# A change to a kernel

A Trainium2 kernel in raw Bass. Each change is traced through the code before it is run; then its result is given, and at the end why.

## The inputs

From the reference program:

~~~python
kernel_name = 'mk_xattn_ffn_d2_seqx_r8_9327f2'
~~~

The reference program's inputs, by name, type and shape:

~~~text
x: float32 [128, 64, 128]
ctx_1024: float32 [128, 64, 128]
L0_xattn_Wq: float32 [128, 128]
L0_xattn_bq: float32 [128]
L0_xattn_Wo: float32 [128, 128]
L0_xattn_bo: float32 [128]
L0_ffn_centroids: float32 [64, 128]
L0_ffn_expert_biases: float32 [64]
L0_ffn_Ws_up: float32 [128, 64]
L0_ffn_Ws_down: float32 [64, 128]
L0_ffn_W_up: float32 [64, 128, 64]
L0_ffn_W_down: float32 [64, 64, 128]
L1_xattn_Wq: float32 [128, 128]
L1_xattn_bq: float32 [128]
L1_xattn_Wk: float32 [128, 128]
L1_xattn_bk: float32 [128]
L1_xattn_Wv: float32 [128, 128]
L1_xattn_bv: float32 [128]
L1_xattn_Wo: float32 [128, 128]
L1_xattn_bo: float32 [128]
L1_ffn_weight: float32 [128, 128]
L1_ffn_ln_gamma: float32 [128]
L1_ffn_ln_beta: float32 [128]
~~~

## The kernel

This version passes the check below. Parts that the changes do not touch are left out, as marked.

~~~python
from contextlib import ExitStack
import numpy as np
import concourse.bass as bass
from concourse import mybir
F32 = mybir.dt.float32
F32R = mybir.dt.float32r
BF16 = mybir.dt.bfloat16
F16 = mybir.dt.float16
I32 = mybir.dt.int32
ALU = mybir.AluOpType
ACT = mybir.ActivationFunctionType
AX = mybir.AxisListType
P = 128
S = 64
D = 128
TILES = 64
H = 16
HD = D // H
# ... lines 19 to 27 left out
def at_least(eng, sem, value):
    if isinstance(value, int) and value <= 0:
        return
    eng.wait_ge(sem, value)
def wait_apart(eng, sem, value, idle):
    at_least(eng, sem, value)
    if not isinstance(value, int):
        eng.sem_inc(idle, 1)
def pipeline(eng, count, lag, unroll, step, looped=None):
    first = -(-lag // unroll) * unroll
# ... lines 38 to 45 left out
def live(t, lag, count):
    return not isinstance(t, int) or 0 <= t - lag < count
def in_order(stages, count):
    def step(t, r):
        for stage, lag in stages:
# ... lines 51 to 53 left out
def attention(nc, cst, dram, x, ctxT, x_res, raw, held, norms, routing, sem, n_tiles=TILES):
# ... lines 55 to 58 left out
    with ExitStack() as mem:
# ... lines 60 to 64 left out
        mv = sb("a_mv", [P, 2, 2])
        ve = sb("a_ve", [P, 2, 1])
        rstd = sb("a_rstd", [P, 2, 1])
# ... lines 68 to 103 left out
        stats = sem("a_stats_done")
        mean_var = sem("a_mean_var")
        rstd_done = sem("a_rstd_done")
        normed = sem("a_normed")
        biased = sem("a_biased")
# ... lines 109 to 127 left out
        preset = sem("a_preset")
# ... lines 129 to 131 left out
        idle = {e: sem(f"a_idle_{e}") for e in ("dve", "sp", "pool")}
# ... lines 133 to 142 left out
        w_turned = sem("s_w_turned")
        w_out = sem("s_w_out")
# ... lines 145 to 151 left out
        first = [(cst["ident"][:], dram["ident"]), (cst["Wq"][:], dram["Wq"]), (cst["bqc"][:], dram["bq"].unsqueeze(1))]
# ... lines 153 to 162 left out
        with nc.Block() as block:
            @block.sync
            def _(sp):
# ... lines 166 to 206 left out
            def _(dve):
# ... lines 208 to 222 left out
                def shift(t, r):
                    at_least(dve, maxed, t + 1)
                    at_least(dve, p_turned, 2 * (t - 1))
                    nc.vector.tensor_tensor(prob[:, r % 2].rearrange("p (g h) k -> p g h k", h=4), ps,
                                            by_group(mx[:, r % 2, :]).unsqueeze(3).to_broadcast([P, 4, 4, S]),
                                            ALU.subtract).then_inc(shifted, 1)
                def invert_sum(t, r):
                    at_least(dve, weighed, t + 1)
                    nc.vector.reciprocal(rden[:, r % 2, :], po[:, :, 8]).then_inc(recip, 1)
# ... lines 232 to 275 left out
                    nc.vector.tensor_scalar(cst["beta"][:], p_beta, 1.0 / (D * D), None, ALU.mult).then_inc(w_chain, 1)
                    dve.wait_ge(w_chain, 2)
                    nc.vector.tensor_scalar(wrec[:], cst["beta"][:], 1e-5, None, ALU.add).then_inc(w_chain, 1)
# ... lines 279 to 283 left out
                    nc.vector.tensor_scalar(cst["wt"][:], wt_raw, wabs[:], 1.5 * 2 ** 23, ALU.mult, ALU.add).then_inc(w_chain, 1)
                def weight_upper():
                    dve.wait_ge(w_chain, 5)
                    nc.vector.tensor_scalar(cst["wt"][:], cst["wt"][:], 1.5 * 2 ** 23, 1.0, ALU.subtract, ALU.min).then_inc(w_chain, 1)
                def weight_lower():
                    dve.wait_ge(w_chain, 6)
                    nc.vector.tensor_scalar(cst["wt"][:], cst["wt"][:], -1.0, None, ALU.max)
                late = {4: weight_sums, 5: weight_mean, 6: weight_inverse, 7: weight_round, 8: weight_upper, 9: weight_lower}
                def step(t, r):
                    if isinstance(t, int) and t == 3:
                        dve.wait_ge(bias_made, 1)
                        nc.vector.tensor_copy(cst["boe"][:], ppT[:, 0, :])
                        nc.vector.tensor_copy(cst["centT"][:], ppT[:, 1, 0:E]).then_inc(bias_out, 1)
                    turn(t, r)
                    if isinstance(t, int) and t == 0:
                        dve.wait_ge(first_landed, 16 * len(first))
# ... lines 300 to 304 left out
                    if isinstance(t, int) and t == 5:
                        dve.wait_ge(o_bias_made, 1)
                        nc.vector.tensor_copy(braw[:, 2:4, :], p_bias.unsqueeze(1).to_broadcast([3, 2, D])).then_inc(o_bias_out, 1)
# ... lines 308 to 313 left out
                nc.vector.memset(cst["mhalf"][:], -0.5).then_inc(preset_dve, 1)
# ... lines 315 to 321 left out
            def _(pool):
                nc.gpsimd.memset(raw[:, :, E // 2 * P:], 0.0).then_inc(raw_padded, 1)
                nc.gpsimd.memset(vx[:], 0.0).then_inc(preset, 1)
                pool.wait_ge(preset, 1)
                for d in range(2):
                    nc.gpsimd.memset(vx[64 * d:64 * d + 64, :, :, :, d, 8], 1.0).then_inc(preset, 1)
                pool.wait_ge(preset, 3)
                def expand(t, k):
                    at_least(pool, qk_out, t + 1)
                    at_least(pool, scored, t - 1)
                    nc.gpsimd.tensor_tensor(kx[:, k], qkT[:, k, 1].unsqueeze(2).to_broadcast([P, 2, 4, S]),
                                            cst["hmask"][:].unsqueeze(1).unsqueeze(3).to_broadcast([P, 2, 4, S]),
                                            ALU.mult).then_inc(keys, 1)
                def low_part(t, k):
                    cols = bass.ds((t // 4 - peeled // 4) * piece, piece)
                    wait_apart(pool, high, t + 2 * k + 2, idle["pool"])
                    nc.gpsimd.tensor_tensor(cst[("wul", "wdl")[k]][:, cols], raw[:, k, cols],
                                            cst[("wuh", "wdh")[k]][:, cols].bitcast(F32), ALU.subtract).then_inc(raw_read, 1)
                def step(t, r):
                    if isinstance(t, int) and t == 0:
                        pool.wait_ge(preset_dve, 1)
                    if isinstance(t, int) and t == 2:
                        pool.wait_ge(second_landed, 16 * len(second))
                    if isinstance(t, int) and t == 5:
# ... lines 346 to 353 stand in the diff
                        norms.scale(pool, 0, idle["pool"])
                    if not isinstance(t, int) and r % 2 == 1:
                        low_part(t - r, r // 2)
# ... lines 357 to 360 left out
                    if isinstance(t, int) and t == looped + 6:
                        routing.fourth_powers(pool, nc.gpsimd, "pool", 0, (1,))
                    if isinstance(t, int) and t == looped + 7:
# ... lines 364 to 381 stand in the diff
                        routing.gates_of(pool, nc.gpsimd, "pool", 0)
                def part(level):
                    return cst["ident"][0:3, level:level + 1]
                def bias_high():
                    pool.wait_ge(tables_landed, 16 * len(tables))
                    pool.wait_ge(o_bias_out, 1)
                    nc.gpsimd.tensor_scalar(braw[:, 0:2, :], braw[:, 0:2, :], float(S), None, ALU.mult).then_inc(parts, 1)
# ... lines 389 to 393 left out
                def bias_first():
                    nc.gpsimd.tensor_scalar(cst["bias3"][0:3], bpart[:], part(0), None, ALU.mult).then_inc(parts, 1)
# ... lines 396 to 400 left out
                def bias_add():
                    pool.wait_ge(parts, 6)
                    nc.gpsimd.tensor_scalar(bpart[:], bpart[:], part(1), None, ALU.mult).then_inc(parts, 1)
                def bias_add_on():
                    pool.wait_ge(parts, 7)
                    nc.gpsimd.tensor_tensor(cst["bias3"][0:3], cst["bias3"][0:3], bpart[:], ALU.add).then_inc(parts, 1)
                def bias_low():
                    pool.wait_ge(parts, 8)
                    nc.gpsimd.tensor_scalar(bpart[:], braw, part(2), None, ALU.mult).then_inc(parts, 1)
                def bias_low_on():
                    pool.wait_ge(parts, 9)
                    nc.gpsimd.tensor_tensor(cst["bias3"][0:3], cst["bias3"][0:3], bpart[:], ALU.add).then_inc(parts, 1)
# ... lines 413 to 418 left out
            def _(act):
# ... lines 420 to 426 left out
                act.wait_ge(first_landed, 16 * len(first))
                def probs_out(t, r):
                    at_least(act, p_turned, 2 * t + 1)
                    at_least(act, weighed, t - 1)
                    nc.scalar.copy(pT[:, r % 2, 0:4], ppT[:, 0:4, :]).then_inc(p_out, 1)
                def probs_out_on(t, r):
                    at_least(act, p_turned, 2 * t + 2)
                    nc.scalar.copy(pT[:, r % 2, 4:8], ppT[:, 4:8, :]).then_inc(p_out, 1)
                def turned_copy(t, r):
                    at_least(act, turned, t + 1)
                    at_least(act, projected, t - 3)
                    nc.scalar.copy(xcT[:, r % 4, 0, :], pt_in).then_inc(turned_out, 1)
# ... lines 439 to 462 left out
                def exponent(t, r):
                    at_least(act, shifted, t + 1)
                    nc.scalar.activation(prob[:, r % 2], prob[:, r % 2], ACT.Exp).then_inc(exped, 1)
                act.sem_inc(high, peeled)
                def high_part(t, k):
# ... lines 468 to 471 left out
                    cols = bass.ds(((t - k) // 4 - peeled // 4) * piece + (k % 2) * (piece // 2), piece // 2)
# ... lines 473 to 485 left out
            def _(pe):
# ... lines 487 to 524 left out
                    nc.tensor.transpose(pt_in, xn[:, r % 2, :], cst["ident"][:]).then_inc(turned, 1)
                def turn_o(t, r):
                    at_least(pe, scaled, t + 1)
                    nc.tensor.transpose(po_turned, o[:, r % 2].rearrange("p h d -> p (h d)"), cst["ident"][:]).then_inc(o_turned, 1)
# ... lines 529 to 568 left out
                        nc.tensor.transpose(ppT[:, 1, 0:E], cent[:], cst["ident"][0:E, 0:E]).then_inc(bias_made, 1)
# ... lines 570 to 572 left out
                            ins = nc.tensor.transpose(ppT[:, 4 + k, :], w1[:, k, :], cst["ident"][:])
# ... lines 574 to 585 left out
class ChunkNorm:
# ... lines 587 to 590 left out
        self.mv = sb("r_mv", [P, 4, 2])
        self.ve = sb("r_ve", [P, 4])
        self.rstd = sb("r_rstd", [P, 4])
        self.xc = sb("r_xc", [P, 4, D])
        self.xn = sb("r_xn", [P, 4, D])
        self.stats = sem("r_stats")
        self.rstd_done = sem("r_rstd")
        self.centred = sem("r_centred")
        self.normed = sem("r_normed")
# ... lines 600 to 612 left out
    def roots(self, pool, half, c, idle):
        ops = self.nc.gpsimd
        wait_apart(pool, self.stats, 2 * c + 2, idle)
        ops.tensor_scalar(self.ve[:], self.mv[:, :, 1], 1e-5, None, ALU.add).then_inc(self.rstd_done, 1)
        wait_apart(pool, self.rstd_done, 2 * c + 1, idle)
        ops.tensor_tensor(self.rstd[:], self.ve[:], half[:].to_broadcast([P, 4]), ALU.pow).then_inc(self.rstd_done, 1)
# ... lines 619 to 622 left out
    def scale(self, pool, c, idle):
        ops = self.nc.gpsimd
        wait_apart(pool, self.rstd_done, 2 * c + 2, idle)
        wait_apart(pool, self.centred, c + 1, idle)
        ops.tensor_tensor(self.xn[:], self.xc[:], self.rstd[:].unsqueeze(2).to_broadcast([P, 4, D]), ALU.mult).then_inc(self.normed, 1)
class Routing:
    SPREAD = 4
    def __init__(self, nc, mem, sem, cst, raw, norms):
        self.nc, self.cst, self.norms = nc, cst, norms
# ... lines 632 to 641 left out
        self.xh = mem.enter_context(nc.sbuf_tensor("r_xh", [P, 3, 512], F32R))
        self.xl = mem.enter_context(nc.sbuf_tensor("r_xl", [P, 3, 512], F32R))
# ... lines 644 to 646 left out
        self.biased = carve([4, E])
        self.m8 = carve([4, TOP])
        self.rep = carve([4, E])
        self.chosen = carve([4, E])
# ... lines 651 to 674 left out
        self.summed = sem("r_summed")
# ... lines 676 to 682 left out
        self.stored = sem("r_stored")
        self.spread = [sem(f"r_spread{k}") for k in range(self.SPREAD)]
        self.idle = {e: sem(f"r_idle_{e}") for e in ("dve", "act", "pool", "sp", "pe")}
# ... lines 686 to 689 left out
            ins = self.nc.tensor.transpose(pt[:, j, :], self.norms.xn[:, j, :], self.cst["ident"][:])
# ... lines 691 to 693 left out
            ins = self.nc.tensor.transpose(pt[:, j, :], self.norms.xn[:, 2 * k + j, :], self.cst["ident"][:])
# ... lines 695 to 698 left out
        ins = self.nc.scalar.copy(self.xh[:, 0, 256 * k:256 * k + 256], pt[:, 0:2, :].rearrange("p j t -> p (j t)"))
# ... lines 700 to 719 left out
        self.nc.scalar.activation(self.th, pt_aff, ACT.Tanh, scale=0.125).then_inc(self.aff_out, 1)
# ... lines 721 to 733 left out
    def top_of(self, dve, c):
        wait_apart(dve, self.biased_done, c + 1, self.idle["dve"])
        for j in range(4):
            ins = self.nc.vector.max(out=self.m8[:, j, :], in_=self.biased[:, j, :])
        ins.then_inc(self.top, 1)
    def mark(self, dve, c, tiles):
        wait_apart(dve, self.top, c + 1, self.idle["dve"])
        for j in tiles:
            ins = self.nc.vector.match_replace(out=self.rep[:, j, :], in_to_replace=self.m8[:, j, :], in_values=self.biased[:, j, :],
                                               imm_value=-SENTINEL)
        if tiles[-1] == 3:
            ins.then_inc(self.marked, 1)
# ... lines 746 to 750 left out
        ins = self.nc.vector.reciprocal(self.gate[:, tile, :], self.den[:, tile, :])
        if tile == 3:
            ins.then_inc(self.inverted, 1)
    def weights(self, eng, ops, name, c):
# ... lines 755 to 759 left out
    def add_up(self, dve, c):
        wait_apart(dve, self.weighed, 2 * c + 2, self.idle["dve"])
        self.nc.vector.tensor_reduce(self.wsum, self.w_top, AX.X, ALU.add).then_inc(self.added_up, 1)
# ... lines 763 to 775 left out
            ins = self.nc.tensor.transpose(pt[0:E, j, :], self.cw[:, j, :], self.cst["ident"][:])
# ... lines 777 to 789 left out
def experts(nc, cst, x_res, norms, routing, entry, y_mean, y_rstd, sem, chunks=TILES // 4):
    GROUPS = (PAIRS + 1) // 2
# ... lines 792 to 795 left out
    with ExitStack() as mem:
# ... lines 797 to 808 left out
        py = psum("e_py", [P, 512])
        pt = psum("e_pt", [P, 4, P])
        pt_aff = pt[:, 0:2, :].rearrange("p a (b e) -> p (a b) e", e=E)
        xh, xl, gt, spread, stored = routing.xh, routing.xl, routing.gt, routing.spread, routing.stored
# ... lines 813 to 824 left out
        idle = {e: sem(f"e_idle_{e}") for e in ("dve", "act", "pool", "sp", "pe")}
# ... lines 826 to 843 left out
        with nc.Block() as block:
            @block.gpsimd
            def _(pool):
# ... lines 847 to 855 left out
                    nc.gpsimd.tensor_tensor(y_rstd[:, bass.ds(c * 4, 4)], y_ve[:, :, 0], cst["mhalf"][:].to_broadcast([P, 4]),
                                            ALU.pow).then_inc(y_rooted, 1)
# ... lines 858 to 860 left out
                def step(n, r, chunk):
# ... lines 862 to 874 left out
                    c, first = chunk(0), isinstance(n, int) and n < GROUPS
# ... lines 876 to 894 left out
            def _(sp):
# ... lines 896 to 914 left out
            def _(dve):
# ... lines 916 to 934 left out
                def step(n, r, chunk):
# ... lines 936 to 951 left out
                    c, first = chunk(0), isinstance(n, int) and n < GROUPS
# ... lines 953 to 988 left out
            def _(act):
# ... lines 990 to 992 left out
                def step(n, r, chunk):
                    i, k = r % GROUPS, r % 3
                    first = isinstance(n, int) and n < GROUPS
# ... lines 996 to 1026 left out
            def _(pe):
# ... lines 1028 to 1030 left out
                        ins = nc.tensor.transpose(pt[:, j, :], yT[:, j * P:(j + 1) * P], cst["ident"][:])
# ... lines 1032 to 1051 left out
                def step(n, r, chunk):
                    i = r % GROUPS
                    first = isinstance(n, int) and n < GROUPS
# ... lines 1055 to 1076 left out
def dft_tables():
# ... lines 1078 to 1085 left out
    cols = lambda m: rows(m).T
# ... lines 1087 to 1091 left out
class Entry:
    def __init__(self, nc, held, ctx, sem):
# ... lines 1094 to 1098 left out
        self.normed = sem("n_normed")
    def load(self, sp, n):
        sp.dma_start(self.cin[:, n % 4], self.ctx[2 * n:2 * n + 2].rearrange("a p d -> p a d")).then_inc(self.loaded[n % 4], 16)
    def norm_in(self, x_res, y_mean, y_rstd, n):
        for j in range(2):
            t = 2 * n + j
            ins = self.nc.vector.tensor_scalar(self.xn[:, n % 2, j], x_res[:, t, :], y_mean[:, t:t + 1], y_rstd[:, t:t + 1],
                                               ALU.subtract, ALU.mult)
        ins.then_inc(self.normed, 1)
def tail(nc, cst, entry, x_res, y_mean, y_rstd, xnT, amax, sem):
    N = TILES // 2
    STEPS = N + 14
    SLOTS = 8
    APART = 8
    DRAINED = N - 10
# ... lines 1114 to 1119 stand in the diff
            return mem.enter_context(nc.sbuf_tensor(name, shape, dt))
        def psum(name, shape):
            return mem.enter_context(nc.psum_tensor(name, shape, F32))
        xf = sb("l_xf", [P, 2, 2, 2, P])
        qkv = sb("l_qkv", [P, SLOTS, 2, 4, D])
        pp = sb("l_pp", [P, 2, 2, 2, D])
        sums = sb("l_sums", [P, 2, 2, G * H])
        rep = sb("l_rep", [P, 2, EXT])
        m8 = sb("l_m8", [P, 2, TOP])
        e = sb("l_e", [P, 2, S])
        w = sb("l_w", [P, 2, S])
        wsum = sb("l_wsum", [P, 2])
        wrec = sb("l_wrec", [P, 2])
        cT = sb("l_cT", [P, P])
        cf = sb("l_cf", [P, 2, 2, G, H])
# ... lines 1135 to 1137 left out
        mv = sb("l_mv", [P, 2, 2, 2])
        ve = sb("l_ve", [P, 2, 2])
        rstd = sb("l_rstd", [P, 2, 2])
# ... lines 1141 to 1146 left out
        pf = [psum(f"l_pf{i}", [P, 2, 2, P]) for i in range(2)]
        pq = psum("l_pq", [P, 2, 512])[:, :, 0:3 * D].rearrange("p j (c d) -> p j c d", d=D)
        po = psum("l_po", [P, 2, P])
        py = psum("l_py", [P, 2, D])
        pt = psum("l_pt", [P, 2, P])
        pd = psum("l_pd", [P, 4, P])
        pab, pw = pd[:, 0:2, :], pd[:, 0, :]
        ext = pd[:].rearrange("p j c -> p (j c)")[:, 2 * P:2 * P + 2 * EXT].rearrange("p (b d) -> p b d", b=2)
        loaded, normed = entry.loaded, entry.normed
# ... lines 1156 to 1159 left out
        products = sem("l_products")
        summed = sem("l_summed")
        preset = sem("l_preset")
        correlated = sem("l_correlated")
# ... lines 1164 to 1167 left out
        chosen = sem("l_chosen")
# ... lines 1169 to 1171 left out
        weights = sem("l_weights")
        w_turned = sem("l_w_turned")
        w_out = sem("l_w_out")
        c_transformed = sem("l_c_transformed")
        c_out = sem("l_c_out")
        mixed = sem("l_mixed")
# ... lines 1178 to 1181 left out
        stats = sem("l_stats")
# ... lines 1183 to 1191 left out
        def on(s, lag):
            return 0 <= s - lag < N
        def group(s, lag):
            return (s - lag) // 4 if s >= lag and (s - lag) % 4 == 0 and (s - lag) // 4 < N // 4 else None
# ... lines 1196 to 1200 left out
        with nc.Block() as block:
            @block.sync
            def _(sp):
                for n in range(4, N):
                    sp.wait_ge(transformed, n - 3)
                    entry.load(sp, n)
            @block.gpsimd
            def _(pool):
                for s in range(STEPS):
                    if on(s, 3):
                        n = s - 3
                        pool.wait_ge(q_out, 2 * n + 2)
                        at_least(pool, summed, n - 1)
                        nc.gpsimd.tensor_tensor(pp[:, n % 2], qkv[:, n % SLOTS, :, 1, :].unsqueeze(1).to_broadcast([P, 2, 2, D]),
                                                qkv[:, n % SLOTS, :, 0:4:2, :].rearrange("p j c d -> p c j d"),
                                                ALU.mult).then_inc(products, 1)
                    if on(s, 9):
                        n = s - 9
                        pool.wait_ge(c_out, n // 4 + 1)
# ... lines 1220 to 1227 stand in the diff
                                                ALU.pow).then_inc(rooted, 1)
                        pool.wait_ge(rooted, 2 * n + 1)
                        nc.gpsimd.tensor_tensor(offset[:, n % 2], neg[:, n % 2], rstd[:, n % 2], ALU.mult).then_inc(rooted, 1)
                    if s == 6:
                        pool.wait_ge(y_stats, 2)
                        nc.gpsimd.tensor_scalar(y_ve[:], y_mv[:, :, 1], 1e-5, None, ALU.add).then_inc(y_rooted, 1)
                        nc.gpsimd.tensor_tensor(y_mean[:, LAST], y_mv[:, :, 0], cst["ones"][:, 0:4], ALU.mult).then_inc(y_rooted, 1)
                        pool.wait_ge(y_rooted, 2)
                        nc.gpsimd.tensor_tensor(y_rstd[:, LAST], y_ve[:], cst["mhalf"][:].to_broadcast([P, 4]),
                                                ALU.pow).then_inc(y_rooted, 1)
            @block.vector
            def _(dve):
                def top_of(g):
                    dve.wait_ge(correlated, g + 1)
                    for b in range(2):
                        ins = nc.vector.max(out=m8[:, b, :], in_=ext[:, b, :])
                    ins.then_inc(top, 1)
                def shift(g):
                    dve.wait_ge(top, g + 1)
                    nc.vector.tensor_tensor(e[:], ext[:, :, 0:S], m8[:, :, TOP - DELAYS:TOP - DELAYS + 1].to_broadcast([P, 2, S]),
                                            ALU.subtract).then_inc(shifted, 1)
                def mark(g):
                    for b in range(2):
                        ins = nc.vector.match_replace(out=rep[:, b, :], in_to_replace=m8[:, b, :], in_values=ext[:, b, :],
                                                      imm_value=-SENTINEL)
                    ins.then_inc(marked, 1)
                def choose(g):
                    dve.wait_ge(marked, g + 1)
                    at_least(dve, w_turned, g)
                    nc.vector.tensor_tensor(w[:], rep[:, :, 0:S], ext[:, :, 0:S], ALU.not_equal).then_inc(chosen, 1)
                def keep(g):
                    dve.wait_ge(chosen, g + 1)
                    dve.wait_ge(exped, g + 1)
                    nc.vector.tensor_tensor(w[:], w[:], e[:], ALU.mult).then_inc(kept, 1)
                def add_up(g):
                    dve.wait_ge(kept, g + 1)
                    nc.vector.tensor_reduce(wsum[:], w[:], AX.X, ALU.add).then_inc(totalled, 1)
                def invert_sum(g):
                    dve.wait_ge(totalled, g + 1)
                    nc.vector.reciprocal(wrec[:], wsum[:]).then_inc(recip, 1)
                def scale(g):
                    dve.wait_ge(recip, g + 1)
                    nc.vector.tensor_tensor(w[:], w[:], wrec[:].unsqueeze(2).to_broadcast([P, 2, S]), ALU.mult).then_inc(weights, 1)
                def largest(n):
                    dve.wait_ge(z_out, n + 1)
                    nc.vector.tensor_reduce(amax[:, n:n + 1], xnT[:, 2 * n * P:2 * (n + 1) * P], AX.X, ALU.max,
                                            apply_absolute_value=True)
                def next_in(n):
                    if not 2 <= n < N:
                        return
                    if n == N - 2:
# ... lines 1279 to 1286 stand in the diff
                        shift(g)
                        mark(g)
                    if on(s, 11):
                        n = s - 11
                        dve.wait_ge(o_projected, n + 1)
# ... lines 1292 to 1297 stand in the diff
                        at_least(dve, rooted, 2 * n - 2)
                        for j in range(2):
                            ins = nc.vector.bn_stats(st[:, n % 2, j, :], x_res[:, 2 * n + j, :])
                        ins.then_inc(stats, 1)
                        dve.wait_ge(stats, 2 * n + 1)
                        for j in range(2):
                            ins = nc.vector.bn_aggr(mv[:, n % 2, j, :], st[:, n % 2, j, :])
                        ins.then_inc(stats, 1)
                        dve.wait_ge(stats, 2 * n + 2)
                        nc.vector.tensor_scalar(neg[:, n % 2], mv[:, n % 2, :, 0], -1.0, None, ALU.mult)
                        nc.vector.tensor_scalar(ve[:, n % 2], mv[:, n % 2, :, 1], 1e-3, None, ALU.add).then_inc(ready, 1)
                    if g is not None:
                        choose(g)
                        keep(g)
# ... lines 1312 to 1324 stand in the diff
                        nc.vector.tensor_scalar(xnT[:, 2 * n * P:2 * (n + 1) * P], pt[:].rearrange("p j t -> p (j t)"),
                                                cst["ln_gamma"][:], cst["ln_beta"][:], ALU.mult, ALU.add).then_inc(z_out, 1)
                        largest(n)
                    if on(s, 14) and s - 14 >= DRAINED:
                        largest(s - 14)
                    if s == 3:
                        dve.wait_ge(y_turned, 1)
                        nc.vector.tensor_tensor(x_res[:, LAST, :], x_res[:, LAST, :], pd[:], ALU.add).then_inc(y_added, 1)
                    if s == 4:
                        dve.wait_ge(y_added, 1)
                        nc.vector.memset(ext[:, :, S:], SENTINEL).then_inc(preset, 1)
# ... lines 1336 to 1344 left out
            def _(act):
                for s in range(STEPS):
                    g = group(s, 9)
                    if g is not None:
                        act.wait_ge(w_turned, g + 1)
                        at_least(act, c_transformed, g)
                        nc.scalar.copy(cT[:], pw).then_inc(w_out, 1)
                    if on(s, 1):
                        n = s - 1
# ... lines 1354 to 1372 stand in the diff
                        at_least(act, z_turned, n - 1)
                        for j in range(2):
                            ins = nc.scalar.activation(zn[:, n % 2, j, :], x_res[:, 2 * n + j, :], ACT.Identity,
                                                       bias=offset[:, n % 2, j:j + 1], scale=rstd[:, n % 2, j:j + 1])
                        ins.then_inc(z_normed, 1)
                    if on(s, 13) and s - 13 >= DRAINED:
                        n = s - 13
                        act.wait_ge(z_turned, n + 1)
                        nc.scalar.activation(xnT[:, 2 * n * P:2 * (n + 1) * P], pt[:], ACT.Identity,
                                             bias=cst["ln_beta"][:], scale=cst["ln_gamma"][:]).then_inc(z_out, 1)
                    if on(s, 2):
                        n = s - 2
                        at_least(act, mixed, n - SLOTS + 1)
                        at_least(act, products, n - SLOTS + 1)
                        for tiles in ((0, 1), (1, 2)) if n < APART else ((0, 2),):
                            some = slice(*tiles)
                            act.wait_ge(projected, 2 * n + tiles[1])
                            nc.scalar.copy(qkv[:, n % SLOTS, some, 1:4, :], pq[:, some])
                            nc.scalar.copy(qkv[S:, n % SLOTS, some, 0, :], pq[0:S, some, 1, :])
# ... lines 1392 to 1397 stand in the diff
                        pe.wait_ge(o_out, n + 1)
                        at_least(pe, added, n)
                        for j in range(2):
# ... lines 1401 to 1410 stand in the diff
                        pe.wait_ge(loaded[n % 4], 16 * (n // 4 + 1))
                        at_least(pe, f_out, n - 1)
                        for j in range(2):
                            for i, src in enumerate((xn[:, n % 2, j], cin[:, n % 4, j])):
                                ins = nc.tensor.matmul(pf[n % 2][:, j, i, :], src, cst["dft"][:, 0:P], start=True, stop=True)
                        ins.then_inc(transformed, 1)
                    if s == 1:
                        for j in range(4):
                            ins = nc.tensor.transpose(pd[:, j, :], entry.yT[:, j * P:(j + 1) * P], cst["ident"][:])
                        ins.then_inc(y_turned, 1)
                    if on(s, 10):
                        n = s - 10
                        pe.wait_ge(mixed, n + 1)
                        at_least(pe, o_out, n)
                        for j in range(2):
                            for i in range(2):
                                ins = nc.tensor.matmul(po[:, j, :], rr[:, n % 2, i, j, :], cst["idft_conv"][:, i * P:i * P + P],
                                                       start=(i == 0), stop=(i == 1))
# ... lines 1429 to 1445 stand in the diff
                        for j in range(2):
                            at_least(pe, q_out, 2 * n + j - 1 if n <= APART else 2 * n)
                            nc.tensor.matmul(pq[:, j, 0, :], xf[:, n % 2, j, 0, :], cst["w1T"][:, 0, :], start=True, stop=False)
                            nc.tensor.matmul(pq[:, j, 1:3, :], xf[:, n % 2, j, 1, :], cst["w1T"][:, 1:3, :], start=False, stop=False)
# ... lines 1450 to 1465 stand in the diff
    with ExitStack() as mem:
        def sb(name, shape, dt=F32):
# ... lines 1468 to 1470 left out
        gall = sb("t_gall", [P, 1])
        bound = sb("t_bound", [P, 2])
# ... lines 1473 to 1478 stand in the diff
        clipped_pool = sem("t_clipped_pool")
        multiplied = sem("t_multiplied")
        summed = sem("t_summed")
        stored = sem("t_stored")
        def columns(c):
            return xnT[:, c * 512:c * 512 + 512]
        with nc.Block() as block:
            @block.vector
            def _(dve):
                nc.vector.tensor_reduce(gcol[:], amax[:], AX.X, ALU.max).then_inc(chain, 1)
                dve.wait_ge(chain, 1)
                nc.vector.tensor_scalar(diag[:], cst["ident"][:], gcol[:], None, ALU.mult).then_inc(chain, 1)
                dve.wait_ge(across, 1)
                nc.vector.tensor_reduce(gall[:], pg[:, 0:P], AX.X, ALU.max).then_inc(chain, 1)
                dve.wait_ge(chain, 3)
                edge = float(np.float32(QB - 1e-5)) / QB
                nc.vector.tensor_scalar(bound[:, 0:1], gall[:], edge, None, ALU.mult)
                nc.vector.tensor_scalar(bound[:, 1:2], gall[:], -edge, None, ALU.mult).then_inc(chain, 1)
# ... lines 1497 to 1511 stand in the diff
                for c in range(CHUNKS):
                    if c not in BY_DVE:
# ... lines 1514 to 1543 stand in the diff
        "ident": np.eye(P, dtype=np.float32),
        "hmask": (np.kron(np.ones((4, 1)), np.kron(np.eye(4), np.ones((HD, 1)))) * float(HD) ** -0.5).astype(np.float32),
        "maskq": np.tile(np.where(r[:, None] > r[None, :], -BIG, 0.0).reshape(2, S // 2, S).transpose(1, 0, 2)[:, :, None],
                         (4, 1, 2, 1)).reshape(P, 2 * P).astype(np.float32),
        "maskk": np.tile(np.eye(S // 2), (4, 4)).astype(np.float32),
        **{k: v.astype(np.float32) for k, v in dft_tables().items()},
    }
def two_layers(nc, d, out):
    with ExitStack() as mem:
# ... lines 1553 to 1565 left out
        cst = {name: sb(name, shape, dt) for name, (shape, dt) in shapes.items()}
        x_res = sb("x_res", [P, TILES, D])
# ... lines 1568 to 1574 left out
        with ExitStack() as ffn:
# ... lines 1576 to 1578 left out
            norms = ChunkNorm(nc, ffn, sem)
            routing = Routing(nc, ffn, sem, cst, raw, norms)
            attention(nc, cst, d, x, d["ctxT"], x_res, raw, held, norms, routing, sem)
            experts(nc, cst, x_res, norms, routing, entry, y_mean, y_rstd, sem)
        xnT2 = sb("xnT2", [P, TILES * P])
        amax = sb("amax", [P, TILES // 2])
        tail(nc, cst, entry, x_res, y_mean, y_rstd, xnT2, amax, sem)
        ternary(nc, cst, x_res, xnT2, amax, out.rearrange(rows, p=2), sem)
# ... lines 1587 to 1613 left out
~~~

## The check

Each version is built for the chip and then run in the instruction-level simulator with its race detector on. The run must end, and the outputs must be finite and agree with the reference within bounds. A version can fail by a data race, a semaphore race, a deadlock, NaN or inf, wrong values, a read of memory that it has not written, or a refusal by the build. The simulator fills memory that was never written with NaN and refuses most reads of bytes that still belong to an earlier tile.

## Change 1, to the kernel above

~~~diff
--- before.py
+++ after.py
@@ -346,8 +346,20 @@
                         pool.wait_ge(bias_out, 1)
                     if live(t, 3, n_tiles):
                         expand(t - 3, (r - 3) % 2)
+                    if live(t, 0, n_tiles):
+                        at_least(pool, stats, 2 * t + 2)
+                        wait_apart(pool, normed, t - 1, idle["pool"])
+                        nc.gpsimd.tensor_scalar(ve[:, r % 2, :], mv[:, r % 2, 1:2], 1e-5, None, ALU.add).then_inc(rstd_done, 1)
+                        at_least(pool, rstd_done, 2 * t + 1)
+                        nc.gpsimd.tensor_tensor(rstd[:, r % 2, :], ve[:, r % 2, :], cst["mhalf"][:], ALU.pow).then_inc(rstd_done, 1)
+                    if live(t, 5, n_tiles):
+                        at_least(pool, normed, t - 4)
+                        nc.gpsimd.tensor_tensor(x_res[:, bass.ds(t - 5, 1), :], x_res[:, bass.ds(t - 5, 1), :],
+                                                cst["boe"][:].unsqueeze(1), ALU.add).then_inc(biased, 1)
                     if isinstance(t, int) and t in bias_parts:
                         bias_parts[t]()
+                    if isinstance(t, int) and t == 12:
+                        norms.roots(pool, cst["mhalf"], 0, idle["pool"])
                     if isinstance(t, int) and t == 13:
                         norms.centre(x_res, 0)
                     if isinstance(t, int) and t == 14:
@@ -364,18 +376,6 @@
                         routing.denominator(pool, nc.gpsimd, "pool", 0)
                     if isinstance(t, int) and t == looped + 8:
                         routing.low_part(pool, 0, 0)
-                    if live(t, 0, n_tiles):
-                        at_least(pool, stats, 2 * t + 2)
-                        wait_apart(pool, normed, t - 1, idle["pool"])
-                        nc.gpsimd.tensor_scalar(ve[:, r % 2, :], mv[:, r % 2, 1:2], 1e-5, None, ALU.add).then_inc(rstd_done, 1)
-                        at_least(pool, rstd_done, 2 * t + 1)
-                        nc.gpsimd.tensor_tensor(rstd[:, r % 2, :], ve[:, r % 2, :], cst["mhalf"][:], ALU.pow).then_inc(rstd_done, 1)
-                    if live(t, 5, n_tiles):
-                        at_least(pool, normed, t - 4)
-                        nc.gpsimd.tensor_tensor(x_res[:, bass.ds(t - 5, 1), :], x_res[:, bass.ds(t - 5, 1), :],
-                                                cst["boe"][:].unsqueeze(1), ALU.add).then_inc(biased, 1)
-                    if isinstance(t, int) and t == 12:
-                        norms.roots(pool, cst["mhalf"], 0, idle["pool"])
                     if isinstance(t, int) and t == looped + 13:
                         routing.weights(pool, nc.gpsimd, "pool", 0)
                     if isinstance(t, int) and t == looped + 15:
@@ -1114,6 +1114,8 @@
     G = 8
     EXT = S + TOP - DELAYS
     LAST = slice(TILES - 4, TILES)
+    LAST_GROUP = N // 4 - 1
+    CHAIN_STEP = N + 3
     cin, xn = entry.cin, entry.xn
     with ExitStack() as mem:
         def sb(name, shape, dt=F32):
@@ -1220,8 +1222,9 @@
                         at_least(pool, inverted, n - 1)
                         gated(n, 0)
                         gated(n, 1).then_inc(mixed, 1)
-                    if on(s, 11):
-                        n = s - 11
+                    lag = 11 if s <= CHAIN_STEP else 12
+                    if on(s, lag) and s != CHAIN_STEP + 1:
+                        n = s - lag
                         pool.wait_ge(ready, n + 1)
                         at_least(pool, z_normed, n - 1)
                         nc.gpsimd.tensor_tensor(rstd[:, n % 2], ve[:, n % 2], cst["mhalf"][:].to_broadcast([P, 2]),
@@ -1279,8 +1282,16 @@
                         dve.wait_ge(y_rooted, 3)
                     dve.wait_ge(transformed, n - 1)
                     entry.norm_in(x_res, y_mean, y_rstd, n)
+                def sum_up(n):
+                    dve.wait_ge(products, n + 1)
+                    at_least(dve, correlated, n // 4 - 1)
+                    cols = slice(2 * H * (n % 4), 2 * H * (n % 4) + 2 * H)
+                    nc.vector.tensor_reduce(sums[:, (n // 4) % 2, :, cols], pp[:, n % 2].rearrange("p c j (h d) -> p c (j h) d", d=HD),
+                                            AX.X, ALU.add).then_inc(summed, 1)
                 for s in range(STEPS):
                     g = group(s, 8)
+                    if g == LAST_GROUP:
+                        g = None
                     if g is not None:
                         next_in(s)
                         top_of(g)
@@ -1292,6 +1303,15 @@
                         nc.vector.tensor_tensor(x_res[:, 2 * n:2 * n + 2, :], x_res[:, 2 * n:2 * n + 2, :], py[:], ALU.add).then_inc(added, 1)
                     if g is None:
                         next_in(s)
+                    if s == CHAIN_STEP:
+                        top_of(LAST_GROUP)
+                        shift(LAST_GROUP)
+                        mark(LAST_GROUP)
+                        choose(LAST_GROUP)
+                        keep(LAST_GROUP)
+                        add_up(LAST_GROUP)
+                        invert_sum(LAST_GROUP)
+                        scale(LAST_GROUP)
                     if on(s, 11):
                         n = s - 11
                         dve.wait_ge(added, n + 1)
@@ -1312,13 +1332,10 @@
                         add_up(g)
                         invert_sum(g)
                         scale(g)
-                    if on(s, 4):
-                        n = s - 4
-                        dve.wait_ge(products, n + 1)
-                        at_least(dve, correlated, n // 4 - 1)
-                        cols = slice(2 * H * (n % 4), 2 * H * (n % 4) + 2 * H)
-                        nc.vector.tensor_reduce(sums[:, (n // 4) % 2, :, cols], pp[:, n % 2].rearrange("p c j (h d) -> p c (j h) d", d=HD),
-                                                AX.X, ALU.add).then_inc(summed, 1)
+                    if on(s, 4) and s != CHAIN_STEP:
+                        sum_up(s - 4)
+                    if s == CHAIN_STEP - 1:
+                        sum_up(N - 1)
                     if on(s, 13) and s - 13 < DRAINED:
                         n = s - 13
                         dve.wait_ge(z_turned, n + 1)
@@ -1354,19 +1371,27 @@
                         act.wait_ge(transformed, n + 1)
                         at_least(act, projected, 2 * (n - 1))
                         nc.scalar.copy(xf[:, n % 2], pf[n % 2][:]).then_inc(f_out, 1)
-                    k = group(s, 8)
-                    if k is not None:
+                    def exponent(k):
                         act.wait_ge(shifted, k + 1)
                         nc.scalar.activation(e[:], e[:], ACT.Exp).then_inc(exped, 1)
+                    def factors_out():
+                        act.wait_ge(c_transformed, g + 1)
+                        at_least(act, mixed, 4 * (g - 1))
+                        nc.scalar.copy(cf[:, g % 2].rearrange("p i t h -> p i (t h)"), pab).then_inc(c_out, 1)
+                    k = group(s, 8)
+                    if k is not None and k != LAST_GROUP:
+                        exponent(k)
+                    if g == LAST_GROUP:
+                        factors_out()
                     if on(s, 10):
                         n = s - 10
                         act.wait_ge(inverted, n + 1)
                         at_least(act, o_projected, n - 1)
                         nc.scalar.copy(oT[:, n % 2], po[:]).then_inc(o_out, 1)
-                    if g is not None:
-                        act.wait_ge(c_transformed, g + 1)
-                        at_least(act, mixed, 4 * (g - 1))
-                        nc.scalar.copy(cf[:, g % 2].rearrange("p i t h -> p i (t h)"), pab).then_inc(c_out, 1)
+                    if s == CHAIN_STEP:
+                        exponent(LAST_GROUP)
+                    if g is not None and g != LAST_GROUP:
+                        factors_out()
                     if on(s, 12):
                         n = s - 12
                         act.wait_ge(rooted, 2 * n + 2)
@@ -1392,6 +1417,29 @@
                             nc.scalar.copy(qkv[0:S, n % SLOTS, some, 0, :], pq[S:, some, 1, :]).then_inc(q_out, tiles[1] - tiles[0])
             @block.tensor
             def _(pe):
+                def correlate(k):
+                    pe.wait_ge(summed, 4 * (k + 1))
+                    at_least(pe, c_out, k)
+                    at_least(pe, chosen, k)
+                    if k == 0:
+                        pe.wait_ge(preset, 1)
+                    for i in range(2):
+                        ins = nc.tensor.matmul(ext[:, :, 0:S], sums[:, k % 2, i, :], cst["idft_corr"][:, i * P:i * P + P],
+                                               start=(i == 0), stop=(i == 1))
+                    ins.then_inc(correlated, 1)
+                def turn_weights(g):
+                    pe.wait_ge(weights, g + 1)
+                    at_least(pe, w_out, g)
+                    nc.tensor.transpose(pw, w[:].rearrange("p b d -> p (b d)"), cst["ident"][:]).then_inc(w_turned, 1)
+                def transform_weights(g):
+                    pe.wait_ge(w_out, g + 1)
+                    at_least(pe, c_out, g)
+                    for i in range(2):
+                        ins = nc.tensor.matmul(pab[:, i, :], cst["dft"][:, i * P:i * P + P], cT[:], start=True, stop=True)
+                    ins.then_inc(c_transformed, 1)
+                def stay_busy(count):
+                    for _ in range(count):
+                        nc.tensor.matmul(pf[0][:, 0, 0, :], cst["ident"][:], cst["ident"][:], start=True, stop=True)
                 for s in range(STEPS):
                     if on(s, 11):
                         n = s - 11
@@ -1401,10 +1449,13 @@
                             nc.tensor.matmul(py[:, j, :], oT[:, n % 2, j, :], cst["w1T"][:, 3, :], start=(j == 0), stop=False)
                         nc.tensor.matmul(py[:], cst["ones3"][:], cst["bias3"][:, 2:4, :], start=False, stop=True).then_inc(o_projected, 1)
                     g = group(s, 9)
+                    if s == CHAIN_STEP:
+                        correlate(LAST_GROUP)
+                    if g == LAST_GROUP:
+                        transform_weights(g)
+                        g = None
                     if g is not None:
-                        pe.wait_ge(weights, g + 1)
-                        at_least(pe, w_out, g)
-                        nc.tensor.transpose(pw, w[:].rearrange("p b d -> p (b d)"), cst["ident"][:]).then_inc(w_turned, 1)
+                        turn_weights(g)
                     if on(s, 1):
                         n = s - 1
                         pe.wait_ge(normed, n + 1)
@@ -1429,17 +1480,16 @@
                         ins.then_inc(inverted, 1)
                     if on(s, 13):
                         n = s - 13
+                        stay_busy({STEPS - 3: 2, STEPS - 2: 4, STEPS - 1: 6}.get(s, 0))
                         pe.wait_ge(z_normed, n + 1)
                         at_least(pe, z_out, n)
                         for j in range(2):
                             ins = nc.tensor.transpose(pt[:, j, :], zn[:, n % 2, j, :], cst["ident"][:])
                         ins.then_inc(z_turned, 1)
                     if g is not None:
-                        pe.wait_ge(w_out, g + 1)
-                        at_least(pe, c_out, g)
-                        for i in range(2):
-                            ins = nc.tensor.matmul(pab[:, i, :], cst["dft"][:, i * P:i * P + P], cT[:], start=True, stop=True)
-                        ins.then_inc(c_transformed, 1)
+                        transform_weights(g)
+                    if s == CHAIN_STEP + 1:
+                        turn_weights(LAST_GROUP)
                     if on(s, 2):
                         n = s - 2
                         pe.wait_ge(f_out, n + 1)
@@ -1450,16 +1500,9 @@
                             nc.tensor.matmul(pq[:, j, 0:2, :], cst["first_rows"][:], cst["bias3"][:, 0:2, :], start=False,
                                              stop=True).then_inc(projected, 1)
                     k = group(s, 7)
-                    if k is not None:
-                        pe.wait_ge(summed, 4 * (k + 1))
-                        at_least(pe, c_out, k)
-                        at_least(pe, chosen, k)
-                        if k == 0:
-                            pe.wait_ge(preset, 1)
-                        for i in range(2):
-                            ins = nc.tensor.matmul(ext[:, :, 0:S], sums[:, k % 2, i, :], cst["idft_corr"][:, i * P:i * P + P],
-                                                   start=(i == 0), stop=(i == 1))
-                        ins.then_inc(correlated, 1)
+                    if k is not None and k != LAST_GROUP:
+                        correlate(k)
+                stay_busy(6)
 def ternary(nc, cst, x_res, xnT, amax, out, sem):
     CHUNKS = TILES // 4
     BY_DVE = (0, 1, 5, 9, 13)
@@ -1473,6 +1516,7 @@
         res = sb("t_res", [P, CHUNKS, 4, D])
         pg = mem.enter_context(nc.psum_tensor("t_pg", [P, 512], F32))
         py = [mem.enter_context(nc.psum_tensor(f"t_py{i}", [P, 4, P], F32)) for i in range(4)]
+        pg_half = pg[:, 0:2 * P].rearrange("p (j d) -> p j d", j=2)
         chain = sem("t_chain")
         across = sem("t_across")
         clipped_dve = sem("t_clipped_dve")
@@ -1497,15 +1541,23 @@
                 dve.wait_ge(chain, 4)
                 def clip(c):
                     nc.vector.tensor_scalar(columns(c), columns(c), bound[:, 0:1], bound[:, 1:2], ALU.min, ALU.max).then_inc(clipped_dve, 1)
-                clip(0)
+                for some in (slice(0, P), slice(P, 512)):
+                    nc.vector.tensor_scalar(columns(0)[:, some], columns(0)[:, some], bound[:, 0:1], bound[:, 1:2],
+                                            ALU.min, ALU.max).then_inc(clipped_dve, 1)
                 clip(1)
-                for c in range(CHUNKS):
+                def add_rows(c, first, last, product):
+                    nc.vector.scalar_tensor_tensor(res[:, c, first:last].rearrange("p j d -> p (j d)"),
+                                                   product.rearrange("p j d -> p (j d)"), cst["beta"][:],
+                                                   x_res[:, 4 * c + first:4 * c + last, :].rearrange("p j d -> p (j d)"),
+                                                   ALU.mult, ALU.add).then_inc(summed, 1)
+                for c in range(CHUNKS - 1):
                     if c + 3 in BY_DVE:
                         clip(c + 3)
                     dve.wait_ge(multiplied, c + 1)
-                    nc.vector.scalar_tensor_tensor(res[:, c].rearrange("p j d -> p (j d)"), py[c % 4][:].rearrange("p j d -> p (j d)"),
-                                                   cst["beta"][:], x_res[:, 4 * c:4 * c + 4, :].rearrange("p j d -> p (j d)"),
-                                                   ALU.mult, ALU.add).then_inc(summed, 1)
+                    add_rows(c, 0, 4, py[c % 4][:])
+                for half in range(2):
+                    dve.wait_ge(multiplied, CHUNKS + half)
+                    add_rows(CHUNKS - 1, 2 * half, 2 * half + 2, (py[3][:, 0:2, :], pg_half)[half])
             @block.gpsimd
             def _(pool):
                 pool.wait_ge(chain, 4)
@@ -1514,30 +1566,45 @@
                         nc.gpsimd.tensor_scalar(columns(c), columns(c), bound[:, 0:1], bound[:, 1:2], ALU.min, ALU.max).then_inc(clipped_pool, 1)
             @block.tensor
             def _(pe):
+                def stay_busy(count):
+                    for _ in range(count):
+                        nc.tensor.matmul(py[3][:, 0, :], cst["ident"][:], cst["ident"][:], start=True, stop=True)
+                stay_busy(2)
                 pe.wait_ge(chain, 2)
                 nc.tensor.matmul(pg[:, 0:P], cst["ones"][:], diag[:], start=True, stop=True).then_inc(across, 1)
+                stay_busy(4)
                 for c in range(CHUNKS):
                     by_dve = sum(b <= c for b in BY_DVE)
-                    if c in BY_DVE:
-                        pe.wait_ge(clipped_dve, by_dve)
-                    else:
+                    if c in BY_DVE and c > 0:
+                        pe.wait_ge(clipped_dve, by_dve + 1)
+                    if c not in BY_DVE:
                         pe.wait_ge(clipped_pool, c + 1 - by_dve)
                     at_least(pe, summed, c - 3)
                     for j in range(4):
-                        ins = nc.tensor.matmul(py[c % 4][:, j, :], columns(c)[:, j * P:(j + 1) * P], cst["wt"][:], start=True, stop=True)
-                    ins.then_inc(multiplied, 1)
+                        if c == 0 and j < 2:
+                            pe.wait_ge(clipped_dve, j + 1)
+                        place = pg_half[:, j - 2, :] if c == CHUNKS - 1 and j > 1 else py[c % 4][:, j, :]
+                        ins = nc.tensor.matmul(place, columns(c)[:, j * P:(j + 1) * P], cst["wt"][:], start=True, stop=True)
+                        if j == 3 or c == CHUNKS - 1 and j == 1:
+                            ins.then_inc(multiplied, 1)
             def store(queue, c):
                 queue.wait_ge(summed, c + 1)
                 queue.dma_start(out[4 * c:4 * c + 4].rearrange("j p d -> p j d"), res[:, c]).then_inc(stored, 16)
+            def store_half(queue, half):
+                c, js = CHUNKS - 1, slice(2 * half, 2 * half + 2)
+                queue.wait_ge(summed, CHUNKS + half)
+                queue.dma_start(out[4 * c + 2 * half:4 * c + 2 * half + 2].rearrange("j p d -> p j d"), res[:, c, js]).then_inc(stored, 16)
             @block.sync
             def _(sp):
                 for c in range(0, CHUNKS, 2):
                     store(sp, c)
-                sp.wait_ge(stored, 16 * CHUNKS)
+                store_half(sp, 1)
+                sp.wait_ge(stored, 16 * (CHUNKS + 1))
             @block.scalar
             def _(act):
-                for c in range(1, CHUNKS, 2):
+                for c in range(1, CHUNKS - 1, 2):
                     store(act, c)
+                store_half(act, 0)
 def host_tables():
     r = np.arange(S)
     return {
~~~

### Trace

1. Diff in order.
 - Attention, Pool step: the `ve`/`rstd` block, the `x_res` bias add and `norms.roots` at t=12 move up, ahead of `bias_parts`, `centre`, `scale`, `low_part` and the routing pieces.
 - Tail constants: `LAST_GROUP`, `CHAIN_STEP`.
 - Tail Pool: the `rstd`/`offset` work changes lag from 11 to 12 after `CHAIN_STEP`.
 - Tail DVE: `sum_up` helper; group 7's chain moves to one step.
 - Tail ACT: `exponent` and `factors_out` move for group 7.
 - Tail PE: helpers, an earlier `correlate`, later `turn_weights`, earlier `transform_weights`, and `stay_busy` into `pf[0]`.
 - Ternary: `pg_half`, split `clip(0)`, split last chunk, `stay_busy` into `py[3]`, half stores.

2. Constants. TILES=64 gives N=32, STEPS=46, DRAINED=22, LAST_GROUP=7, CHAIN_STEP=35. Group 7 normally falls at s=35 (lag 7), s=36 (lag 8) and s=37 (lag 9).

3. Attention: are the moved reads still fed? `cst["mhalf"]` is read from t=0, and `pool.wait_ge(preset_dve, 1)` at t=0 stays above. `cst["boe"]` is first read at t=5, and `pool.wait_ge(bias_out, 1)` stands just above the insertion. `norms.roots` carries its own `stats` and `rstd_done` waits, and still precedes `scale` at t=14. All moved instructions bring their waits along.

4. Attention: could Pool now wait for `stats` 2t+2 while DVE waits in the same step for a Pool piece that used to come first? That needs DVE to consume, before its statistics of step t, something Pool produces later in step t. In attention's own vector block the printed DVE lines show only `bias_made`, `o_bias_made`, `first_landed`, `maxed`, `p_turned` and `weighed` waits, and `w_chain` waits in the late pieces; none of these is incremented by a printed Pool line. DVE's routing calls and statistics are left out, so this cannot be closed entirely. In the looped part, `low_part` follows work that does not wait on it in print.

5. Sums. DVE at s=34 does `sum_up(30)`, then `sum_up(31)`, and s=35 is excluded, so every n is summed once and `summed` ends at 32. `sum_up(31)` waits for `products` 32, which Pool makes at the head of s=34 after `q_out` 64 (ACT, s=33) and `summed` 30 (DVE, s=33). No cycle. The slot of `sums` is 1, guarded by `correlated` 6.

6. PE at s=35. `correlate(7)` waits for `summed` 32 (DVE s=34), `c_out` 7 (ACT s=33) and `chosen` 7 (DVE s=32). The write goes to the `pd` bank. Its last readers are ACT copying `pab` for group 6, covered by `c_out`, and DVE `choose(6)` reading `ext`, covered by `chosen`. The two accumulating matmuls are adjacent with start on the first, so no other start clears their bits.

7. DVE at s=35. First comes `o_projected` 25, produced by PE at the very head of s=35. Then `top_of(7)` waits for `correlated` 8, and the chain follows with its semaphore waits kept in each function. `choose(7)` needs `w_turned` 7, from PE s=33. `keep(7)` needs `exped` 8, from ACT s=35. ACT reaches that after `inverted` 26, which PE gives at s=35 from `mixed` 26 (Pool s=34) and `o_out` 25 (ACT s=34). Does PE stop between `correlate` and that matmul? No transpose or other `weights` wait stands there at s=35, so the chain moves.

8. PE at s=36 calls `turn_weights(7)`: `weights` 8 comes from DVE s=35, after the last read of `ext`; `w_out` 7 is old. The write of `pw` to the same bank is therefore ordered. ACT s=37 starts with `w_turned` 8, copies `cT`, increments `w_out`. PE s=37 `transform_weights(7)` waits for that, and its preceding `o_projected` block needs only `o_out` 27 and `added` 26, both from s=36. ACT then does `factors_out` with `g` equal to 7, before its `inverted` 28 wait. It overwrites `cf` slot 1 after `mixed` 24, so group 5's reads are finished.

9. Pool at s=37 waits for `c_out` 8 in `gated` n=28. ACT gives it at s=37 without needing anything Pool does at s=37: `inverted` 28 needs `mixed` 28, from Pool s=36. Pool then handles n=25.

10. The lag change. At s=35, n=24; at s=36 nothing; at s=37, n=25; at s=43, n=31. No n is skipped or doubled. ACT at lag 12 needs `rooted` 2n+2 from the same step's Pool, with `factors_out` ahead of it. DVE at s=38 (n=27) needs `rooted` 52, that is n=25 at Pool s=37. Slot reuse of `ve`, `neg` and `rstd` keeps `rooted` 2n-2 and `z_normed` n-1. At s=37 the latter is 24, from ACT s=35.

11. ACT `z_out` at s=35 (n=22) follows `exponent(7)`; PE s=36 needs `z_out` 23, which waits on nothing PE does later. The drain closes in the same way at 43 to 45.

12. `stay_busy` in tail writes `pf[0]` from s=43. ACT last reads `pf[0]` for n=30, and PE waited for `f_out` 31 and 32 at s=32 and 33, so there is no bank conflict. Operands are `cst["ident"]`, already used by PE. The last six carry no increment. In the next phase `t_pg` may occupy that bank; its first writer is PE too, and the Trainium skill's tensor page says matmuls start and complete in program order, so `across` follows them.

13. Ternary, `stay_busy` into `py[3]`: the first real user is c=3 with `start=True` on the same engine, and DVE reads it only after `multiplied` 4. Each such tile is [128,4,128] fp32, one whole bank, so DVE's read of `pg` does not share it. Whichever tail bank `py[3]` inherits, its readers belong to the block that has ended; how the block end synchronises is not printed, though earlier phases in this file reuse PSUM across block ends.

14. Clips. `clipped_dve` gets 2 for chunk 0, 3 for chunk 1, 4, 5, 6 for chunks 5, 9, 13. PE waits 1 at j=0, 2 at j=1 (covering columns 128 to 511), then `by_dve + 1`: c=1 gives 3, c=13 gives 6. The loop to c=14 still calls `clip` at 2, 6 and 10.

15. Last chunk. `multiplied`: 15 from c=0..14, 16 at c=15 j=1, 17 at j=3. DVE waits 16 and 17. While DVE reads `py[3]`, PE writes `pg_half`: a different bank. `pg` was last read by `gall`, ahead of `chain` 3 and every clip PE waited for. `summed` 12 frees `py[3]` from c=11. Each `scalar_tensor_tensor` has one PSUM input, legal for VectorE.

16. Stores. SP: 8 chunks plus half 1 at `summed` 17. ACT: 1 to 13, seven chunks, plus half 0 at `summed` 16. In all 17 DMAs, 272 counts, equal to `16 * (CHUNKS + 1)`; only the full total is waited for, as the DMA page asks.

17. Weighing. No fault is found in print. The riskiest new access is PE writing the `pd` bank early for group 7, closed by `at_least(pe, chosen, k)` and `at_least(pe, c_out, k)`. The residue is a deadlock in the partly hidden attention order of step 4. The forecast is that the version passes.

Verdict before the run: it passes the check (chance of passing: 85 in 100).

### Result

The version passed the check. It also gave the right result on a Trainium2 chip.

## Why change 1 passed

A near version failed with a data race:

~~~text
PsumBankConflict: PSUM bank conflict (core 0): DVE READ(t_py3) and the earlier PE WRITE(t_py3) both use PSUM bank 4, partitions 0-31, and nothing orders them: the earlier instruction is PE instruction #7566 and engine DVE is only synchronized with PE instructions through #7564.
Prior Instruction I-18158 :  PE Matmult out=[dt.float32@t_py3_set+384:[[512, 128], [1, 128]]] in=[dt.float32@wt_set:[[128, 128], [1, 128]], dt.float32@xnT2_set+8064:[[8192, 128], [1, 128]]] start_tensor_calc=True stop_tensor_calc=True tile_size=(128, 128) tile_position=(0, 0)  update:S[t_multiplied]++1
[cut]
~~~

From that version to this one:

~~~diff
--- before.py
+++ after.py
@@ -1517,4 +1517,5 @@
         pg = mem.enter_context(nc.psum_tensor("t_pg", [P, 512], F32))
         py = [mem.enter_context(nc.psum_tensor(f"t_py{i}", [P, 4, P], F32)) for i in range(4)]
+        pg_half = pg[:, 0:2 * P].rearrange("p (j d) -> p j d", j=2)
         chain = sem("t_chain")
         across = sem("t_across")
@@ -1545,7 +1546,7 @@
                                             ALU.min, ALU.max).then_inc(clipped_dve, 1)
                 clip(1)
-                def add_rows(c, first, last):
+                def add_rows(c, first, last, product):
                     nc.vector.scalar_tensor_tensor(res[:, c, first:last].rearrange("p j d -> p (j d)"),
-                                                   py[c % 4][:, first:last].rearrange("p j d -> p (j d)"), cst["beta"][:],
+                                                   product.rearrange("p j d -> p (j d)"), cst["beta"][:],
                                                    x_res[:, 4 * c + first:4 * c + last, :].rearrange("p j d -> p (j d)"),
                                                    ALU.mult, ALU.add).then_inc(summed, 1)
@@ -1554,8 +1555,8 @@
                         clip(c + 3)
                     dve.wait_ge(multiplied, c + 1)
-                    add_rows(c, 0, 4)
+                    add_rows(c, 0, 4, py[c % 4][:])
                 for half in range(2):
                     dve.wait_ge(multiplied, CHUNKS + half)
-                    add_rows(CHUNKS - 1, 2 * half, 2 * half + 2)
+                    add_rows(CHUNKS - 1, 2 * half, 2 * half + 2, (py[3][:, 0:2, :], pg_half)[half])
             @block.gpsimd
             def _(pool):
@@ -1583,5 +1584,6 @@
                         if c == 0 and j < 2:
                             pe.wait_ge(clipped_dve, j + 1)
-                        ins = nc.tensor.matmul(py[c % 4][:, j, :], columns(c)[:, j * P:(j + 1) * P], cst["wt"][:], start=True, stop=True)
+                        place = pg_half[:, j - 2, :] if c == CHUNKS - 1 and j > 1 else py[c % 4][:, j, :]
+                        ins = nc.tensor.matmul(place, columns(c)[:, j * P:(j + 1) * P], cst["wt"][:], start=True, stop=True)
                         if j == 3 or c == CHUNKS - 1 and j == 1:
                             ins.then_inc(multiplied, 1)
~~~

The place most open to breakage is the split last chunk in the ternary phase. `multiplied` 16 is raised at j=1, so DVE reads `py[3][:, 0:2, :]` while PE still issues j=2 and j=3. The line that keeps this legal is `place = pg_half[:, j - 2, :] if c == CHUNKS - 1 and j > 1 else py[c % 4][:, j, :]`: the late matmuls write `t_pg`, another bank. Its earlier contents were read into `gall` before `chain` 3, ahead of every clip that PE waited for.

In the near version all four products stayed in `py[c % 4]`. The message names DVE reading `t_py3` against a PE write at `t_py3_set+384`, with `xnT2_set+8064`, which is tile 63: c=15, j=3. DVE was synchronised only through #7564, likely j=1. The columns are disjoint, but the message still reports bank 4, partitions 0-31.

The deciding rule is in the Trainium skill's PSUM page and agrees with the message: two engines in one bank and quadrant collide even on disjoint columns. The moved group 7 chain holds by its kept waits, such as `at_least(pe, chosen, k)` and `at_least(pe, c_out, k)`. The run also passed on the chip.

The trace in hindsight. The forecast was right. Step 15 decided it: "While DVE reads `py[3]`, PE writes `pg_half`: a different bank", the same separation whose absence fails in the near version. Step 17 ranked the `pd` bank as riskiest instead; its closing lines hold too.

Step 1 is false in two places. First, it puts `norms.roots` "ahead of `bias_parts`". In the new code `bias_parts[t]()` comes first, then roots at t=12, ahead of `centre`. Second, it lists a "later `turn_weights`": for group 7 the call moved from near the head of s=37 to the end of s=36, which is earlier, and step 8 places it at s=36 correctly. Nothing later rests on either slip.

Steps 4 and 13 rested on left-out lines: DVE's routing and statistics, and block-end synchronisation. The pass settles both for this program: no deadlock, and no conflict from PSUM reused across phases.

To carry over. When a last chunk is split so that one engine reads the first half while PE still writes the second, check that the halves lie in different PSUM banks or quadrants, since disjoint columns of one bank and quadrant still collide.
